# A change to a kernel

A Trainium2 kernel in Tile for eight cores. Each change is traced through the code before it is run; then its result is given, and at the end why.

## The inputs

From the reference program:

~~~python
kernel_name = 'mk_conv_attn_hybrid_d2_conv_nchw512_r4_e19f9f'
~~~

The reference program's inputs, by name, type and shape, before any split over the cores:

~~~text
x: bfloat16 [16, 128, 16, 16]
L0_conv_Wq: bfloat16 [128, 128, 3, 3]
L0_conv_Wk: bfloat16 [128, 128, 3, 3]
L0_conv_Wv: bfloat16 [128, 128, 3, 3]
L0_conv_Wc: bfloat16 [128, 128, 3, 3]
L0_conv_gamma: bfloat16 [128]
L0_conv_beta: bfloat16 [128]
L1_attn_wq_s: bfloat16 [128, 128]
L1_attn_wk_s: bfloat16 [128, 128]
L1_attn_wv_r: bfloat16 [128, 32]
L1_attn_wq_r: bfloat16 [128, 128]
L1_attn_wk_ret: bfloat16 [16, 16]
L1_attn_w_out: bfloat16 [128, 128]
L1_ffn_Wg: bfloat16 [128, 8]
L1_ffn_W1: bfloat16 [8, 128, 512]
L1_ffn_W2: bfloat16 [8, 512, 128]
~~~

## The kernel

This version passes the check below. Parts that the changes do not touch are left out, as marked.

~~~python
import numpy as np
import ml_dtypes
from contextlib import ExitStack
from concourse import mybir
import concourse.bass as bass
from concourse.libnrt import PhysicalAddress, get_dma_mask_from_physical, logical_to_physical_core_id
BF = mybir.dt.bfloat16
F32 = mybir.dt.float32
U32 = mybir.dt.uint32
ACT = mybir.ActivationFunctionType
ALU = mybir.AluOpType
AX = mybir.AxisListType
# ... lines 13 to 18 stand in the diff
    p = np.arange(128)
    ident = np.eye(128)
    center = np.eye(128) - 1.0 / 128
    ones = np.full((128, 128), 1.0 / 128)
    maskneg = np.where((p[:, None] % 8) == (p[None, :] // 16), 0.0, -1e30)
    block = ((p[:, None] // 16) == (p[None, :] // 16)).astype(np.float64)
    rep = ((p[:, None] % 16) == (p[None, :] % 16)).astype(np.float64) * (p[:, None] < 16)
    c = np.concatenate([ident, center, ones, maskneg, block, rep], axis=1).astype(ml_dtypes.bfloat16)
    nl = (p // 8) % 2
    g = [(nl == n).astype(np.float32)[:, None] / (64 * 512) * np.ones((1, 128), np.float32) for n in range(2)]
    g.append(np.tile(np.arange(8, dtype=np.float32)[None], (128, 1)))
    g.append((p % 32 == 16).astype(np.float32)[:, None])
    return c, np.ascontiguousarray(np.concatenate(g, axis=1).astype(np.float32))
def kernel(tc, ins, outs):
    nc = tc.nc
    out = outs[0]
    x = ins["x"]
    cnp, gnp = _consts()
    cten = nc.inline_tensor(cnp, name="kconst_bf")
    gten = nc.inline_tensor(gnp, name="kconst_g")
    with ExitStack() as es:
        msched = es.enter_context(ExitStack())
        msched.enter_context(tc.manual_schedule())
        sb = es.enter_context(tc.sbuf_pool(name="sb", bufs=1))
        es0 = es.enter_context(ExitStack())
        ps0 = es0.enter_context(tc.psum_pool(name="ps0", bufs=8))
        warm = sb.tile([128, 512], BF, name="warm")
        nc.vector.memset(warm[:].bitcast(U32), 0)
        pid = nc.sync.partition_id()
        pidv = nc.vector.partition_id()
        pidp = nc.gpsimd.partition_id()
        def psP(shape, dt=F32):
            return ps0.tile(shape, dt, name="psP", tag="P", bufs=8)
        cst = sb.tile([128, 6, 128], BF, name="cst")
        xl = sb.tile([128, 16, 4, 16], BF, name="xl")
        wn = [sb.tile([128, 128, 9], BF, name=f"wn{i}") for i in range(4)]
        G = sb.tile([128, 265], F32, name="G")
        wsrc = [ins[w].rearrange("o i a b -> o (i a b)") for w in ("L0_conv_Wq", "L0_conv_Wk", "L0_conv_Wv", "L0_conv_Wc")]
        def wload(eng, i):
            eng.dma_start(out=wn[i][:].rearrange("p a b -> p (a b)"), in_=wsrc[i])
        nc.scalar.dma_start(out=cst[:].rearrange("p a b -> p (a b)")[:, 0:128], in_=cten[:, 0:128])
        wload(nc.scalar, 0)
        nc.scalar.preload_act_table_set("natural_log_exp_and_others")
        start = nc.s_assert_within(nc.sync.snap(2 * pid - 1 + (pid == 0) - (pid == 7)), 0, 12, skip_runtime_bounds_check_because=WHY)
        nc.sync.dma_start(out=xl[:], in_=x.rearrange("n c h w -> c n h w")[:, :, bass.ds(start, 4), :])
        wload(nc.sync, 1)
        wload(nc.sync, 2)
        nc.sync.dma_start(out=cst[:].rearrange("p a b -> p (a b)")[:, 128:768], in_=cten[:, 128:768])
        wqs = sb.tile([128, 8, 16], BF, name="wqs")
# ... lines 68 to 71 left out
        xo = sb.tile([128, 2, 256], BF, name="xo")
        nc.sync.dma_start(out=xo[:], in_=x.rearrange("n c h w -> c n (h w)")[:, bass.ds(2 * pid, 2), :])
        wqr = sb.tile([128, 128], BF, name="wqr")
        wvr = sb.tile([128, 32], BF, name="wvr")
        wout = sb.tile([128, 128], BF, name="wout")
        wkr = sb.tile([16, 16], BF, name="wkr")
        gb = sb.tile([128, 2], BF, name="gb")
        wg = sb.tile([128, 8], BF, name="wg")
        pn = sb.tile([128, 16, 6, 18], BF, name="pn")
        pv = sb.tile([128, 6, 18, 16], BF, name="pv")
        nc.vector.memset(pn[:].rearrange("p a b c -> p (a b c)").bitcast(U32), 0)
        nc.gpsimd.memset(pv[:].rearrange("p a b c -> p (a b c)").bitcast(U32), 0)
        eps5 = sb.tile([128, 1], F32, name="eps5")
        nc.vector.memset(eps5[:], 1e-5)
        nhalf = sb.tile([128, 2], F32, name="nhalf")
        nc.vector.memset(nhalf[:], -0.5)
        rv = nc.s_assert_within(nc.vector.snap(1 + (pidv == 0) - (pidv == 7)), 0, 2, skip_runtime_bounds_check_because=WHY)
        rp = nc.s_assert_within(nc.gpsimd.snap(1 + (pidp == 0) - (pidp == 7)), 0, 2, skip_runtime_bounds_check_because=WHY)
        imk = [[sb.tile([128, 18, 16], BF, name=f"im{b}{k}") for k in range(3)] for b in range(2)]
        ev = sb.tile([128, 16, 256], BF, name="ev")
        wqp = sb.tile([128, 8, 32], BF, name="wqp")
        wkp = sb.tile([128, 8, 32], BF, name="wkp")
        rva = [sb.tile([128, 2, 33], BF, name=f"rva{b}") for b in range(2)]
        wcat = sb.tile([128, 160], BF, name="wcat")
# ... lines 96 to 98 left out
        nc.gpsimd.dma_start(out=G[:], in_=gten[:, :])
        for b in range(2):
            for k in range(3):
                nc.gpsimd.memset(imk[b][k][:].rearrange("p b c -> p (b c)").bitcast(U32), 0)
# ... lines 103 to 105 left out
        nc.sync.dma_start(out=wout[:], in_=ins["L1_attn_w_out"][:, :])
        nc.sync.dma_start(out=wg[:], in_=ins["L1_ffn_Wg"][:, :])
        w1 = sb.tile([128, 8, 512], BF, name="w1")
        w2 = sb.tile([128, 8, 4, 128], BF, name="w2")
        for q in range(2):
            s = slice(4 * q, 4 * q + 4)
            nc.sync.dma_start(out=w1[:, s, :], in_=ins["L1_ffn_W1"].rearrange("e d f -> d e f")[:, s, :])
            nc.sync.dma_start(out=w2[:, s, :, :], in_=ins["L1_ffn_W2"].rearrange("e (p k) d -> p e k d", k=4)[:, s, :, :])
        nc.gpsimd.memset(wqp[:].rearrange("p a b -> p (a b)").bitcast(U32), 0)
        nc.gpsimd.memset(wkp[:].rearrange("p a b -> p (a b)").bitcast(U32), 0)
        for b in range(2):
            nc.gpsimd.memset(rva[b][:], 1.0)
        nc.gpsimd.tensor_copy(wcat[:, 128:144], wvr[:, 16:32])
        nc.gpsimd.tensor_tensor(wcat[:, 144:160], wvr[:, 0:16], wvr[:, 16:32], ALU.subtract)
        nc.gpsimd.tensor_copy(wqp[:, :, 0:16], wqs[:])
        nc.gpsimd.tensor_copy(wkp[:, :, 0:16], wks[:])
        nc.gpsimd.memset(ev[:].rearrange("p a b -> p (a b)").bitcast(U32), 0)
# ... lines 123 to 126 left out
        ones16 = G[:, 264:265]
        nm = sb.tile([128, 2, 4, 32], BF, name="nm")
        nc.gpsimd.memset(nm[:].rearrange("p a b c -> p (a b c)").bitcast(U32), 0)
        ident = cst[:, 0, :]
# ... lines 131 to 135 left out
        iota = G[:, 256:264]
        wpd = psP([128, 512])
        def dummy(n, m=512, pd=wpd):
            for _ in range(n):
                nc.tensor.matmul(pd[:, 0:m], warm[:, 0:128], warm[:, 0:m], start=True, stop=True)
        wt = [[sb.tile([128, 5 - z, 128], BF, name=f"wt{i}{z}") for z in range(2)] for i in range(4)]
        def tap(w, t):
            return w[t // 5][:, t % 5, :]
        def wtrans_pe(i):
            pts = [psP([128, 5 - z, 128], BF) for z in range(2)]
            for t in range(9):
                nc.tensor.transpose(pts[t // 5][:, t % 5, :], wn[i][:, :, t], ident)
# ... lines 148 to 154 left out
        def gram():
            pg = psP([128, 2, 128])
            for z, w in enumerate((wqs, wks)):
                nc.tensor.matmul(pg[:, z, :], w[:].rearrange("p a b -> p (a b)"), w[:].rearrange("p a b -> p (a b)"), start=True, stop=True)
            nc.vector.tensor_tensor(gk[:], pg[:], bmask.unsqueeze(1).to_broadcast([128, 2, 128]), ALU.mult)
        def conv_qk(i):
            p = psP([128, 16, 2, 16])
            for t in range(9):
                if i == 1 and t == 5:
                    gram()
                kh, kw = t // 3, t % 3
                nc.tensor.matmul(p[:], tap(wt[i], t), pn[:, :, 1 + kh:3 + kh, kw:kw + 16], start=(t == 0), stop=(t == 8))
# ... lines 167 to 169 left out
        nc.scalar.copy(wt[0][0][:], pt0[0][:])
        nc.vector.tensor_copy(wt[0][1][:], pt0[1][:])
        nc.vector.tensor_copy(pn[:, :, bass.ds(rv, 4), 1:17], xl[:])
        dummy(3)
        pq = conv_qk(0)
        pt1 = wtrans_pe(1)
        nc.scalar.copy(wt[1][0][:], pt1[0][:])
        nc.vector.tensor_copy(wt[1][1][:], pt1[1][:])
        pt2 = wtrans_pe(2)
        q_ = sb.tile([128, 4, 128], BF, name="q_")
        nc.scalar.activation(q_[:].rearrange("c a (n x) -> c a n x", x=8), pq.rearrange("c n (a x) -> c a n x", x=8), ACT.Copy, scale=float(1.0 / np.sqrt(128.0)))
        pk = conv_qk(1)
        nc.vector.tensor_copy(wt[2][1][:], pt2[1][:])
        nc.scalar.copy(wt[2][0][:], pt2[0][:])
        pg2 = psP([128, 2, 128])
# ... lines 185 to 188 left out
        nc.scalar.copy(k_[:].rearrange("c a (x n) -> c (a x) n", x=8), pk.rearrange("c n w -> c w n"))
        pvt = [psP([128, 2, 128]) for _ in range(2)]
        def conv_v(a):
            r, h = a // 2, a % 2
            for t in range(9):
                kh, kw = t // 3, t % 3
                nc.tensor.matmul(pvt[r][:, h, :], pv[:, 1 + r + kh, kw + 8 * h:kw + 8 * h + 8, :].rearrange("c w n -> c (w n)"), tap(wt[2], t), start=(t == 0), stop=(t == 8))
        conv_v(0)
        pS = [psP([128, 2, 128]) for _ in range(2)]
        for a in range(4):
            nc.tensor.matmul(pS[a // 2][:, a % 2, :], ident, mneg, start=True, stop=False)
# ... lines 200 to 202 left out
        pg3 = psP([128, 2, 128])
# ... lines 204 to 207 left out
        E = [sb.tile([128, 2, 128], BF, name=f"E{r}") for r in range(2)]
        ssum = [sb.tile([128, 2], F32, name=f"ssum{r}") for r in range(2)]
        rs = [sb.tile([128, 2], F32, name=f"rs{r}") for r in range(2)]
# ... lines 211 to 213 left out
        for r in range(2):
            nc.vector.tensor_reduce(nmax[r][:], pS[r][:], AX.X, ALU.max, negate=True)
        for r in range(2):
            for h in range(2):
                nc.scalar.activation(E[r][:, h, :], pS[r][:, h, :], ACT.Exp, bias=nmax[r][:, h:h + 1], accum_out=ssum[r][:, h:h + 1])
        nc.vector.tensor_copy(vt[0][:], pvt[0][:])
        gq = sb.tile([128, 128], F32, name="gq")
        nc.vector.tensor_copy(gq[:], pg3[:, 1])
        nc.vector.scalar_tensor_tensor(gr[:], pg3[:, 0], 1.0, gq[:], ALU.mult, ALU.mult, accum_out=gs[:])
        nc.vector.tensor_copy(vt[1][:], pvt[1][:])
        pK = psP([128, 16])
        nc.tensor.matmul(pK[:], rep, wkr[:], start=True, stop=True)
        pE = [psP([128, 2, 128], BF) for _ in range(2)]
        pV = [psP([128, 2, 128]) for _ in range(2)]
        for r in range(2):
            for h in range(2):
                nc.tensor.transpose(pE[r][:, h, :], E[r][:, h, :], ident)
        pg4 = psP([1, 128])
        nc.tensor.matmul(pg4[:], gs[:], bmf[:], start=True, stop=True)
        nc.vector.tensor_copy(ET[0][:], pE[0][:])
        nc.scalar.copy(ET[1][:], pE[1][:])
        for r in range(2):
            nc.vector.reciprocal(rs[r][:], ssum[r][:])
            for h in range(2):
                nc.tensor.matmul(pV[r][:, h, :], ET[r][:, h, :], vt[r][:, h, :], start=True, stop=True)
        nc.vector.tensor_tensor(a2a[:, 0:2], pV[0][:], rs[0][:].unsqueeze(2).to_broadcast([128, 2, 128]), ALU.mult)
        for h in range(2):
            nc.scalar.activation(a2a[:, 2 + h, :], pV[1][:, h, :], ACT.Copy, scale=rs[1][:, h:h + 1])
        y = sb.tile([128, 512], BF, name="y")
        with tc.collective(replica_groups=GROUPS, shared_outs=[y[:]], sems=1) as cc:
            (rsem,) = cc.sems
            inc = cc.remote_dma_broadcast_einops(y[:], a2a[:].rearrange("p a b -> p (a b)"), remote_sem=rsem, rearrange="R (S a) f -> S (R a) f")
            cc.wait_inc(rsem, inc, acquire=[y[:]])
        cc = es.enter_context(tc.collective(replica_groups=GROUPS, shared_outs=[ev[:]], sems=3))
        nc.vector.tensor_scalar(gl[:], pg4[:], 200.0, 0.0, ALU.is_lt, ALU.add, accum_out=gc[:])
        wkb = sb.tile([128, 8, 16], BF, name="wkb")
        nc.vector.tensor_tensor(wkb[:], bmask.rearrange("p (a b) -> p a b", a=8), pK[:].unsqueeze(1).to_broadcast([128, 8, 16]), ALU.mult)
        pt3 = wtrans_pe(3)
        nc.scalar.copy(wt[3][0][:], pt3[0][:])
        nc.scalar.copy(wt[3][1][:], pt3[1][:])
        pW = psP([128, 2, 128], BF)
        nc.tensor.transpose(pW[:, 0, :], wkb[:].rearrange("p a b -> p (a b)"), ident)
        nc.tensor.transpose(pW[:, 1, :], wqr[:], ident)
        wTT = sb.tile([128, 2, 128], BF, name="wTT")
        nc.vector.tensor_copy(wTT[:], pW[:])
        pU = psP([128, 128])
        nc.tensor.matmul(pU[:], wTT[:, 1, :], wTT[:, 0, :], start=True, stop=True)
        nc.scalar.copy(wcat[:, 0:128], pU[:])
        safe = nc.values_load(gc[0:1, 0:1].bitcast(mybir.dt.int32), min_val=0, max_val=COUNT, skip_runtime_bounds_check_because="it counts 128 comparisons")
        es0.close()
        msched.close()
        def rest(exact, es):
            msched = es.enter_context(ExitStack())
            msched.enter_context(tc.manual_schedule())
            sb = es.enter_context(tc.sbuf_pool(name="sb1", bufs=1))
            wk = es.enter_context(tc.sbuf_pool(name="wk", bufs=2))
# ... lines 270 to 293 stand in the diff
            rstd = sb.tile([128, 2], F32, name="rstd")
            nc.scalar.activation(rstd[:], var[:], ACT.Ln, bias=eps5[:], scale=-1.0)
            nc.scalar.activation(rstd[:], rstd[:], ACT.Exp, scale=-0.5)
            z_ = [sb.tile([128, 16, 16], F32, name=f"z{n}") for n in range(2)]
            nc.vector.tensor_scalar(z_[0][:].rearrange("c a b -> c (a b)"), pT[:, 0].rearrange("c R r h x -> c (R r h x)"), mm[:, 0, 0:1], None, ALU.subtract)
            sc = sb.tile([128, 2], F32, name="sc")
            nc.vector.tensor_scalar(sc[:], rstd[:], gbf[:, 0:1], None, ALU.mult)
            nc.vector.tensor_scalar(z_[1][:].rearrange("c a b -> c (a b)"), pT[:, 1].rearrange("c R r h x -> c (R r h x)"), mm[:, 1, 0:1], None, ALU.subtract)
            for n in range(2):
                nc.scalar.activation(imk[n][1][:, 1:17, :], z_[n][:], ACT.Relu, bias=gbf[:, 1:2], scale=sc[:, n:n + 1])
                nc.vector.tensor_copy(imk[n][0][:, 1:17, 1:16], imk[n][1][:, 1:17, 0:15])
                nc.vector.tensor_copy(imk[n][2][:, 1:17, 0:15], imk[n][1][:, 1:17, 1:16])
            t1 = [sb.tile([128, 128], F32, name=f"t1{v}") for v in range(4)]
            mv1 = [sb.tile([128, 2, 2], F32, name=f"mv1{b}") for b in range(2)]
            rst1 = [sb.tile([128, 2], F32, name=f"rst1{b}") for b in range(2)]
            nmr = [sb.tile([128, 1], F32, name=f"nmr{b}") for b in range(2)]
            xt1 = [sb.tile([128, 128], BF, name=f"xt1{v}") for v in range(4)]
            xn1 = [sb.tile([128, 256], BF, name=f"xn1{b}") for b in range(2)]
            sqt = [[sb.tile([128, 2, 128], BF, name=f"sq{b}{i}") for i in range(2)] for b in range(2)]
            skt = [sb.tile([128, 2, 256], BF, name=f"sk{b}") for b in range(2)]
            u = [sb.tile([128, 2, 8, 16], F32, name=f"u{b}") for b in range(2)]
# ... lines 315 to 350 stand in the diff
                else:
                    nc.vector.tensor_scalar(sqt[b][i][:], pq[:, :, i * 128:(i + 1) * 128], 0.25, None, ALU.mult)
            def k_ev(b, pk):
                nc.vector.tensor_copy(skt[b][:], pk[:])
            def guard(b):
                if exact:
                    nc.vector.tensor_scalar(skt[b][:], skt[b][:], ones16, None, ALU.add)
                    for i in range(2):
                        for p in range(2):
                            pm = psA([128, 2, 2, 256])
                            for g in range(2):
                                for k in range(2):
                                    o = 64 * p + 32 * k
                                    nc.tensor.matmul(pm[:, k, g, :], sqt[b][i][o:o + 16, g, :], skt[b][o:o + 16, g, :], start=True, stop=True)
                            nc.vector.tensor_reduce(nm[:, :, 2 * p:2 * p + 2, 16].rearrange("q g k -> q k g"), pm[:], AX.X, ALU.max, negate=True)
                        pn_ = psA([128, 2, 128], BF)
                        for g in range(2):
# ... lines 368 to 534 stand in the diff
                evb = ev[:].rearrange("p (m b) f -> p b m f", b=2)[:, b]
                rsem = cc.sems[z]
                for arm in tc.SwitchCoreId(engines=[mybir.EngineType.Pool], n=128):
                    me = arm.logical % 8
                    base = arm.logical - me
                    tgt = PhysicalAddress.from_phys(logical_to_physical_core_id(base), arm.pa.node_id)
                    if me != 0:
                        mask = get_dma_mask_from_physical(arm.pa.phys, tgt.phys)
                        cc.remote_dma(ev[:, 2 * me + b, ks], t3[b][:, ks], remote_sem=rsem, pid=tgt.pnc, routing_id=tgt.rid, dma_engine_mask=mask)
                    else:
                        tot = 0
                        for m in range(1, 8):
                            tot += bin(get_dma_mask_from_physical(logical_to_physical_core_id(base + m), tgt.phys)).count("1")
                        if z == 0:
                            cc.wait_entry_barrier(synchronizes=[ev[:]])
                        cc.wait_inc(rsem, tot, acquire=[evb[:, :, ks]])
                if z != 1:
# ... lines 552 to 559 stand in the diff
            stats1(1)
            rsqrt1(0)
# ... lines 562 to 668 stand in the diff
        with branch.Else():
            with ExitStack() as arm:
                rest(True, arm)
~~~

## The check

Each version is built for the chip and then run in the instruction-level simulator with its race detector on. The run must end, and the outputs must be finite and agree with the reference within bounds. A version can fail by a data race, a semaphore race, a deadlock, NaN or inf, wrong values, a read of memory that it has not written, or a refusal by the build. The simulator fills memory that was never written with NaN and refuses most reads of bytes that still belong to an earlier tile. Tile gives a tile its slot at its first write; tiles of one tag take their slots in the order in which the code first writes them, while other ready work may be reordered; a deadlock over slots is found when the kernel is built.

## Change 1, to the kernel above

~~~diff
--- before.py
+++ after.py
@@ -13,6 +13,19 @@
 GROUPS = [list(range(8))]
 COUNT = int(np.float32(128).view(np.int32))
 WHY = "the core index is in range(8), so the clamped row is in range"
+ORDER = (
+    "sim 0 0, sim 0 1, exp 0 0, T1b, pu 0, xn11, exp 0 1, rva 0, qk1k, u 0, retr 0 0, sk1, sim 1 1, retr 0 1, exp 1 1, sim 1 0, pr 0, rsm 0, qk1q, red 0, "
+    "pu 1, o2 0, exp 1 0, d1 0, sq1 0, rva 1, sq1 1, sim 2 0, th 0, u 1, sim 3 0, w0 0, exp 2 0, retr 1 0, o1 0, retr 1 1, ob 0, exp 3 0, retr 2 0, rsm 1, "
+    "pr 1, sim 2 1, o2 1, red 1, T 0, sim 3 1, exp 2 1, d1 1, ao 0, X 0, t2 0, exp 3 1, retr 2 1, bn 0, tb 0, ag 0, rsm 2, pr 2, th 1, rs 0, o2 2, red 2, "
+    "w0 1, load, d1 2, xt 0, o1 1, G 0, ob 1, retr 3 0, xn 0, th 2, T 1, retr 3 1, w0 2, ao 1, up 1, o1 2, pr 3, rsm 3, X 1, up 3, red 3, silu 1, t2 1, d1 "
+    "3, L 0, o2 3, tb 1, bn 1, ob 2, th 3, ag 1, silu 3, down 1, Lc 0, w0 3, re 1, mx 0, o1 3, T 2, rs 1, up 2, dd 0, mi 0, ao 2, tw 0, ob 3, up 0, id 0, "
+    "xt 1, silu 2, cw 0, T 3, X 2, G 1, down 3, silu 0, ao 3, t2 2, X 3, xn 1, bn 2, tb 2, L 1, t2 3, up 4, ag 2, Lc 1, bn 3, tb 3, up 6, re 2, mx 1, ag 3, "
+    "silu 4, comb 1, rs 2, mi 1, re 3, dd 1, down 0, comb 3, id 1, rs 3, tw 1, xt 2, silu 6, up 7, comb 0, cw 1, G 2, xt 3, down 4, xn 2, silu 7, G 3, up "
+    "9, xn 3, L 2, comb 4, down 2, silu 9, Lc 2, up 14, mx 2, comb 2, L 3, mi 2, down 7, dd 2, silu 14, Lc 3, id 2, mx 3, up 13, mi 3, dd 3, comb 7, id 3, "
+    "down 6, tw 2, tw 3, silu 13, cw 2, up 8, comb 6, down 9, silu 8, up 15, cw 3, comb 9, down 13, silu 15, up 10, down 8, silu 10, comb 13, up 11, comb "
+    "8, down 15, silu 11, up 5, comb 15, down 10, silu 5, down 11, comb 10, up 12, comb 11, down 5, silu 12, tot 2, comb 5, down 14, fin 2, down 12, comb "
+    "14, tot 1, comb 12, tot 0, fin 1, tot 3, fin 0, fin 3 "
+)
 def input_shard_spec():
     return {}
 def _consts():
@@ -270,24 +283,34 @@
             ps = es.enter_context(tc.psum_pool(name="ps", bufs=2, reuse_waits="tile"))
             def psA(shape, dt=F32):
                 return ps.tile(shape, dt, name="psA", tag="A", bufs=2)
-            def psC(shape, dt=F32):
-                return ps.tile(shape, dt, name="psC", tag="C", bufs=4)
+            def psR(shape, dt=F32):
+                return ps.tile(shape, dt, name="psR", tag="R", bufs=2)
+            bankP = ps.tile([128, 2, 256], F32, name="bankP", tag="P", bufs=1)
+            bankM = ps.tile([128, 4, 128], F32, name="bankM", tag="M", bufs=1)
+            turn = {"P": 0, "M": 0}
+            def psP():
+                turn["P"] += 1
+                return bankP[:, turn["P"] % 2]
+            def psM(dt=F32):
+                turn["M"] += 1
+                r = bankM[:, turn["M"] % 4]
+                return r if dt == F32 else r.bitcast(BF)
             e2 = sb.tile([128, 2], F32, name="e2")
-            pT = psC([128, 2, 8, 2, 2, 8], BF)
-            pdm = psC([128, 512])
+            pT = psR([128, 2, 8, 2, 2, 8], BF)
+            pdm = psR([128, 512])
             dummy(3, pd=pdm)
             ysq = sb.tile([128, 512], BF, name="ysq")
             nc.vector.tensor_reduce(e2[:, 0:1], y[:], AX.X, ALU.add)
             nc.scalar.activation(ysq[:], y[:], ACT.Square, accum_out=e2[:, 1:2])
             for a in range(4):
                 nc.tensor.transpose(pT[:, :, :, a // 2, a % 2, :].rearrange("c n R x -> c R n x"), y[:, a * 128:(a + 1) * 128], ident)
-            pG = psC([128, 2, 2])
+            pG = psM()[:, 0:4].rearrange("p (a b) -> p a b", a=2)
             dummy(2, pd=pdm)
             for n in range(2):
                 nc.tensor.matmul(pG[:, n, :], G[:, n * 128:(n + 1) * 128], e2[:], start=True, stop=True)
             dummy(6, pd=pdm)
             mm = sb.tile([128, 2, 2], F32, name="mm")
-            nc.vector.tensor_copy(mm[:], pG[:])
+            nc.vector.tensor_copy(mm[:], pG)
             var = sb.tile([128, 2], F32, name="var")
             for n in range(2):
                 nc.vector.scalar_tensor_tensor(var[:, n:n + 1], mm[:, n, 0:1], mm[:, n, 0:1], mm[:, n, 1:2], ALU.mult, ALU.subtract)
@@ -315,36 +338,37 @@
             X = {}
             def xconv(v):
                 b, i = v // 2, v % 2
-                X[v] = (psA if b == 0 else psC)([128, 128])
-                nc.tensor.matmul(X[v][:], xo[:, b, 128 * i:128 * i + 128], ident, start=True, stop=False)
+                X[v] = psA([128, 128])[:] if b == 0 else psP()[:, 0:128]
+                nc.tensor.matmul(X[v], xo[:, b, 128 * i:128 * i + 128], ident, start=True, stop=False)
                 for n, t in enumerate((1, 4, 7, 0, 3, 6, 2, 5, 8)):
                     kh, kw = t // 3, t % 3
-                    nc.tensor.matmul(X[v][:], imk[b][kw][:, kh + 8 * i:kh + 8 * i + 8, :].rearrange("c h w -> c (h w)"), tap(wt[3], t), start=False, stop=(n == 8))
+                    nc.tensor.matmul(X[v], imk[b][kw][:, kh + 8 * i:kh + 8 * i + 8, :].rearrange("c h w -> c (h w)"), tap(wt[3], t), start=False, stop=(n == 8))
             def stats1(v):
                 b, i = v // 2, v % 2
                 st = wk.tile([128, 6], F32, name="st1")
-                nc.vector.bn_stats(st[:], X[v][:])
+                nc.vector.bn_stats(st[:], X[v])
                 nc.vector.bn_aggr(mv1[b][:, i, :], st[:])
             def rsqrt1(b):
                 nc.scalar.activation(rst1[b][:], mv1[b][:, :, 1], ACT.Ln, bias=eps5[:])
                 nc.scalar.activation(rst1[b][:], rst1[b][:], ACT.Exp, scale=-0.5)
             def norm1(b):
                 nc.vector.scalar_tensor_tensor(nmr[b][:], mv1[b][:, 1, 0:1], -1.0, rst1[b][:, 1:2], ALU.mult, ALU.mult)
-                nc.vector.tensor_scalar(xt1[2 * b][:], X[2 * b][:], mv1[b][:, 0, 0:1], rst1[b][:, 0:1], ALU.subtract, ALU.mult)
-                nc.scalar.activation(xt1[2 * b + 1][:], X[2 * b + 1][:], ACT.Identity, bias=nmr[b][:], scale=rst1[b][:, 1:2])
+                nc.vector.tensor_scalar(xt1[2 * b][:], X[2 * b], mv1[b][:, 0, 0:1], rst1[b][:, 0:1], ALU.subtract, ALU.mult)
+                nc.scalar.activation(xt1[2 * b + 1][:], X[2 * b + 1], ACT.Identity, bias=nmr[b][:], scale=rst1[b][:, 1:2])
             def trans1(b):
-                p = psC([128, 2, 128], BF)
+                p = psM(BF).rearrange("p (a b) -> p a b", a=2)
                 for i in range(2):
                     nc.tensor.transpose(p[:, i], xt1[2 * b + i][:], ident)
-                nc.vector.tensor_copy(xn1[b][:], p[:].rearrange("c a b -> c (a b)"))
+                return p
+            def xn1_ev(b, p):
+                nc.vector.tensor_copy(xn1[b][:], p.rearrange("c a b -> c (a b)"))
             def keep1(v):
-                nc.scalar.copy(t1[v][:], X[v][:])
-            def qk_pe(b):
-                pq, pk = psC([128, 2, 256]), psC([128, 2, 256])
-                for w, p in ((wkp, pk), (wqp, pq)):
-                    for g in range(2):
-                        nc.tensor.matmul(p[:, g], w[:, 4 * g:4 * g + 4, :].rearrange("p a b -> p (a b)"), xn1[b][:], start=True, stop=True)
-                return pq, pk
+                nc.scalar.copy(t1[v][:], X[v])
+            def qk_pe(b, w):
+                p = psR([128, 2, 256])
+                for g in range(2):
+                    nc.tensor.matmul(p[:, g], w[:, 4 * g:4 * g + 4, :].rearrange("p a b -> p (a b)"), xn1[b][:], start=True, stop=True)
+                return p
             def q_ev(b, i, pq, act):
                 if act:
                     nc.scalar.activation(sqt[b][i][:], pq[:, :, i * 128:(i + 1) * 128], ACT.Copy, scale=0.25)
@@ -368,167 +392,187 @@
                             nc.tensor.transpose(pn_[:, g, :], nm[:, g].rearrange("p a b -> p (a b)"), ident)
                         nc.vector.tensor_tensor(sqt[b][i][:], sqt[b][i][:], pn_[:], ALU.add)
             def u_pe(b):
-                p = psC([128, 2, 256])
+                p, r = psP().rearrange("p (a b) -> p a b", a=2), psM()[:, 0:64].rearrange("p (a b) -> p a b", a=2)
                 for k in range(2):
-                    nc.tensor.matmul(p[:, k, 0:160], xn1[b][:, k * 128:(k + 1) * 128], wcat[:], start=True, stop=True)
-                return p
+                    nc.tensor.matmul(p[:, k], xn1[b][:, k * 128:(k + 1) * 128], wcat[:, 0:128], start=True, stop=True)
+                for k in range(2):
+                    nc.tensor.matmul(r[:, k], xn1[b][:, k * 128:(k + 1) * 128], wcat[:, 128:160], start=True, stop=True)
+                return p, r
+            def rv_ev(b, p):
+                nc.vector.tensor_copy(rva[b][:, :, 0:32], p[1])
             def u_ev(b, p):
-                nc.vector.tensor_copy(rva[b][:, :, 0:32], p[:, :, 128:160])
-                nc.vector.tensor_copy(u[b][:].rearrange("p a b c -> p a (b c)"), p[:, :, 0:128])
-            Es, Rs = {}, {}
-            T = [{} for _ in range(4)]
-            def sim(v, p):
+                nc.vector.tensor_copy(u[b][:].rearrange("p a b c -> p a (b c)"), p[0])
+            Z = {}
+            t2 = [sb.tile([128, 128], F32, name=f"t2{v}") for v in range(4)]
+            t2b = [sb.tile([128, 128], BF, name=f"t2b{v}") for v in range(4)]
+            xn2 = [sb.tile([128, 128], BF, name=f"xn2{v}") for v in range(4)]
+            cws = [sb.tile([128, 8], F32, name=f"cw{v}") for v in range(4)]
+            prod = [sb.tile([128, 8, 128], BF, name=f"prod{v}") for v in range(4)]
+            t3 = [sb.tile([128, 256], BF, name=f"t3{b}") for b in range(2)]
+            outv = out.rearrange("n c h w -> c n (h w)")
+            EXPS = 2
+            def tmp(key, v, shape, dt=F32, bufs=4):
+                Z[key, v] = wk.tile(shape, dt, name=key, bufs=bufs)
+                return Z[key, v]
+            def o_sim(v, p):
                 b, i = v // 2, v % 2
-                pa = psA([128, 2, 2, 2, 128])
+                pa = Z["pa", v, p] = psA([128, 2, 2, 2, 128])
                 for g in range(2):
                     for j in range(2):
                         for k in range(2):
                             o = 64 * p + 32 * k
                             nc.tensor.matmul(pa[:, k, g, j, :], skt[b][o:o + 32, g, j * 128:(j + 1) * 128], sqt[b][i][o:o + 32, g, :], start=True, stop=True)
-                Ea = wk.tile([128, 2, 2, 2, 128], BF, name="Ea", bufs=8)
-                nc.scalar.activation(Ea[:], pa[:], ACT.Exp)
-                Es[v, p] = Ea
-            def retr(v, p):
+            def o_exp(v, p):
+                Ea = Z["E", v, p] = wk.tile([128, 2, 2, 2, 128], BF, name="Ea", bufs=8)
+                nc.scalar.activation(Ea[:], Z["pa", v, p][:], ACT.Exp)
+            def o_retr(v, p):
                 b = v // 2
                 if p == 0:
-                    Rs[v] = psC([128, 8, 33])
+                    Z["R", v] = psR([128, 8, 33])
                 for g in range(2):
                     for k in range(2):
                         h = 4 * g + 2 * p + k
                         for j in range(2):
-                            nc.tensor.matmul(Rs[v][:, h, :], Es[v, p][:, k, g, j, :], rva[b][:, j, :], start=(j == 0), stop=(j == 1))
-            def tail_a(v):
-                R = Rs[v]
-                pr = wk.tile([128, 8, 16], F32, name="pr")
-                rsm = wk.tile([128, 8], F32, name="rsm", bufs=3)
-                dd = wk.tile([128, 8], F32, name="dd", bufs=3)
-                nc.vector.tensor_tensor(pr[:], R[:, :, 16:32], u[v // 2][:, v % 2], ALU.mult)
-                nc.vector.reciprocal(rsm[:], R[:, :, 32])
-                nc.vector.tensor_reduce(dd[:], pr[:], AX.X, ALU.add)
-                if True:
-                    nc.vector.scalar_tensor_tensor(dd[:], dd[:], -0.25, rsm[:], ALU.mult, ALU.mult)
+                            nc.tensor.matmul(Z["R", v][:, h, :], Z["E", v, p][:, k, g, j, :], rva[b][:, j, :], start=(j == 0), stop=(j == 1))
+            def o_pr(v):
+                nc.vector.tensor_tensor(tmp("pr", v, [128, 8, 16])[:], Z["R", v][:, :, 16:32], u[v // 2][:, v % 2], ALU.mult)
+            def o_rsm(v):
+                nc.vector.reciprocal(tmp("rsm", v, [128, 8])[:], Z["R", v][:, :, 32])
+            def o_red(v):
+                nc.vector.tensor_reduce(tmp("dd", v, [128, 8])[:], Z["pr", v][:], AX.X, ALU.add)
+            def o_d1(v):
+                dd = Z["dd", v]
+                if v < EXPS:
+                    nc.vector.scalar_tensor_tensor(dd[:], dd[:], -0.25, Z["rsm", v][:], ALU.mult, ALU.mult)
                     nc.vector.tensor_scalar(dd[:], dd[:], 80.0, None, ALU.min)
                 else:
-                    nc.vector.tensor_tensor(dd[:], dd[:], rsm[:], ALU.mult)
-                o2 = wk.tile([128, 8, 16], F32, name="o2", bufs=3)
-                nc.vector.tensor_tensor(o2[:], R[:, :, 0:16], rsm[:].unsqueeze(2).to_broadcast([128, 8, 16]), ALU.mult)
-                T[v].update(rsm=rsm, dd=dd, o2=o2)
-            def tail_act(v):
-                th = wk.tile([128, 8], F32, name="th")
-                if True:
-                    nc.scalar.activation(th[:], T[v]["dd"][:], ACT.Exp)
+                    nc.vector.tensor_tensor(dd[:], dd[:], Z["rsm", v][:], ALU.mult)
+            def o_o2(v):
+                nc.vector.tensor_tensor(tmp("o2", v, [128, 8, 16])[:], Z["R", v][:, :, 0:16], Z["rsm", v][:].unsqueeze(2).to_broadcast([128, 8, 16]), ALU.mult)
+            def o_th(v):
+                th = tmp("th", v, [128, 8])
+                if v < EXPS:
+                    nc.scalar.activation(th[:], Z["dd", v][:], ACT.Exp)
                 else:
-                    nc.scalar.activation(th[:], T[v]["dd"][:], ACT.Tanh, scale=0.125)
-                T[v]["th"] = th
-            def tail_b(v):
-                R, th, rsm = Rs[v], T[v]["th"], T[v]["rsm"]
-                w0 = wk.tile([128, 8], F32, name="w0")
-                if True:
+                    nc.scalar.activation(th[:], Z["dd", v][:], ACT.Tanh, scale=0.125)
+            def o_w0(v):
+                th, w0 = Z["th", v], tmp("w0", v, [128, 8])
+                if v < EXPS:
                     nc.vector.tensor_scalar(th[:], th[:], 1.0, None, ALU.add)
                     nc.vector.reciprocal(th[:], th[:])
-                    nc.vector.tensor_tensor(w0[:], th[:], rsm[:], ALU.mult)
                 else:
                     nc.vector.tensor_scalar(th[:], th[:], 0.5, 0.5, ALU.mult, ALU.add)
-                    nc.vector.tensor_tensor(w0[:], th[:], rsm[:], ALU.mult)
-                o1 = wk.tile([128, 8, 16], F32, name="o1")
-                nc.vector.tensor_tensor(o1[:], R[:, :, 16:32], w0[:].unsqueeze(2).to_broadcast([128, 8, 16]), ALU.mult)
-                ob = wk.tile([128, 128], BF, name="ob")
-                nc.vector.tensor_tensor(ob[:].rearrange("p (h c) -> p h c", h=8), o1[:], T[v]["o2"][:], ALU.add)
-                T[v]["ob"] = ob
-            aos, xn2, cws = {}, {}, {}
-            def tail_c(v, eng=None):
-                pO = psC([128, 128], BF)
-                nc.tensor.transpose(pO[:], T[v]["ob"][:], ident)
-                aos[v] = sb.tile([128, 128], BF, name=f"ao{v}")
-                (eng or nc.vector.tensor_copy)(aos[v][:], pO[:])
-            t2 = [sb.tile([128, 128], F32, name=f"t2{v}") for v in range(4)]
-            def tail_e(v):
-                pX = psC([128, 128])
-                st = wk.tile([128, 6], F32, name="st")
-                mv = wk.tile([128, 2], F32, name="mv")
-                nc.tensor.matmul(pX[:], aos[v][:], wout[:], start=True, stop=True)
-                nc.vector.tensor_tensor(t2[v][:], pX[:], t1[v][:], ALU.add)
-                nc.vector.bn_stats(st[:], t2[v][:])
-                nc.vector.bn_aggr(mv[:], st[:])
-                rst = wk.tile([128, 1], F32, name="rst2")
-                T[v].update(mv=mv, rst=rst)
-            def tail_rs(v):
-                rst, mv = T[v]["rst"], T[v]["mv"]
-                nc.scalar.activation(rst[:], mv[:, 1:2], ACT.Ln, bias=eps5[:])
-                nc.scalar.activation(rst[:], rst[:], ACT.Exp, scale=-0.5)
-            def tail_f(v):
-                xt = wk.tile([128, 128], BF, name="xt")
-                nc.vector.tensor_scalar(xt[:], t2[v][:], T[v]["mv"][:, 0:1], T[v]["rst"][:], ALU.subtract, ALU.mult)
-                T[v]["xt"] = xt
+                nc.vector.tensor_tensor(w0[:], th[:], Z["rsm", v][:], ALU.mult)
+            def o_o1(v):
+                nc.vector.tensor_tensor(tmp("o1", v, [128, 8, 16])[:], Z["R", v][:, :, 16:32], Z["w0", v][:].unsqueeze(2).to_broadcast([128, 8, 16]), ALU.mult)
+            def o_ob(v):
+                nc.vector.tensor_tensor(tmp("ob", v, [128, 8, 16], BF)[:], Z["o1", v][:], Z["o2", v][:], ALU.add)
+            def o_T(v):
+                Z["pO", v] = psM(BF)[:, 0:128]
+                nc.tensor.transpose(Z["pO", v], Z["ob", v][:].rearrange("p h c -> p (h c)"), ident)
+            def o_ao(v):
+                nc.vector.tensor_copy(tmp("ao", v, [128, 128], BF)[:], Z["pO", v])
+            def o_X(v):
+                Z["pX", v] = psM()
+                nc.tensor.matmul(Z["pX", v], Z["ao", v][:], wout[:], start=True, stop=True)
+            def o_t2(v):
+                nc.vector.tensor_tensor(t2[v][:], Z["pX", v], t1[v][:], ALU.add)
+            def o_tb(v):
                 nc.gpsimd.tensor_copy(t2b[v][:], t2[v][:])
-            def tail_g(v, eng=None):
-                pXT = psC([128, 128], BF)
-                nc.tensor.transpose(pXT[:], T[v]["xt"][:], ident)
-                xn2[v] = sb.tile([128, 128], BF, name=f"xn2{v}")
-                (eng or nc.vector.tensor_copy)(xn2[v][:], pXT[:])
-            def router_a(v):
-                pL = psC([128, 8])
-                nc.tensor.matmul(pL[:], xn2[v][:], wg[:], start=True, stop=True)
-                L = wk.tile([128, 8], F32, name="L")
-                nc.vector.tensor_copy(L[:], pL[:])
-                srt = wk.tile([128, 8], F32, name="srt")
-                idx = wk.tile([128, 8], U32, name="idx")
-                nc.vector.max(srt[:], L[:])
-                d12 = wk.tile([128, 1], F32, name="d12")
-                nc.vector.tensor_tensor(d12[:], srt[:, 0:1], srt[:, 1:2], ALU.subtract)
-                nc.vector.max_index(idx[:], srt[:], L[:])
-                idf = wk.tile([128, 8], F32, name="idf")
-                nc.vector.tensor_copy(idf[:], idx[:])
-                T[v].update(d12=d12, idf=idf)
-            def router_act(v):
-                tw = wk.tile([128, 1], F32, name="tw")
-                nc.scalar.activation(tw[:], T[v]["d12"][:], ACT.Tanh, scale=0.5)
-                T[v]["tw"] = tw
-            def router_b(v):
-                eng = nc.vector
-                tw, idf = T[v]["tw"], T[v]["idf"]
-                w12 = wk.tile([128, 2], F32, name="w12")
+            def o_bn(v):
+                nc.vector.bn_stats(tmp("st", v, [128, 6])[:], t2[v][:])
+            def o_ag(v):
+                nc.vector.bn_aggr(tmp("mv", v, [128, 2])[:], Z["st", v][:])
+            def o_re(v):
+                nc.vector.tensor_scalar(tmp("rst", v, [128, 1])[:], Z["mv", v][:, 1:2], 1e-5, None, ALU.add)
+            def o_rs(v):
+                if v < 1:
+                    rst = tmp("rst", v, [128, 1])
+                    nc.scalar.activation(rst[:], Z["mv", v][:, 1:2], ACT.Ln, bias=eps5[:])
+                    nc.scalar.activation(rst[:], rst[:], ACT.Exp, scale=-0.5)
+                else:
+                    nc.gpsimd.tensor_tensor(Z["rst", v][:], Z["rst", v][:], nhalf[:, 0:1], ALU.pow)
+            def o_xt(v):
+                nc.vector.tensor_scalar(tmp("xt", v, [128, 128], BF)[:], t2[v][:], Z["mv", v][:, 0:1], Z["rst", v][:], ALU.subtract, ALU.mult)
+            def o_G(v):
+                Z["pG", v] = psM(BF)[:, 0:128]
+                nc.tensor.transpose(Z["pG", v], Z["xt", v][:], ident)
+            def o_xn(v):
+                nc.vector.tensor_copy(xn2[v][:], Z["pG", v])
+            def o_L(v):
+                Z["pL", v] = psM()
+                nc.tensor.matmul(Z["pL", v][:, 0:8], xn2[v][:], wg[:], start=True, stop=True)
+            def o_Lc(v):
+                nc.vector.tensor_copy(tmp("L", v, [128, 8])[:], Z["pL", v][:, 0:8])
+            def o_mx(v):
+                nc.vector.max(tmp("srt", v, [128, 8])[:], Z["L", v][:])
+            def o_dd(v):
+                nc.vector.tensor_tensor(tmp("d12", v, [128, 1])[:], Z["srt", v][:, 0:1], Z["srt", v][:, 1:2], ALU.subtract)
+            def o_mi(v):
+                nc.vector.max_index(tmp("idx", v, [128, 8], U32)[:], Z["srt", v][:], Z["L", v][:])
+            def o_tw(v):
+                nc.scalar.activation(tmp("tw", v, [128, 1])[:], Z["d12", v][:], ACT.Tanh, scale=0.5)
+            def o_id(v):
+                (nc.gpsimd if v > 0 else nc.vector).tensor_copy(tmp("idf", v, [128, 8])[:], Z["idx", v][:])
+            def o_cw(v):
+                eng = nc.gpsimd if v > 0 else nc.vector
+                w12, c8, tw = tmp("w12", v, [128, 2]), tmp("c8", v, [128, 2, 8]), Z["tw", v]
                 eng.tensor_scalar(w12[:, 0:1], tw[:], 0.5, 0.5, ALU.mult, ALU.add)
                 eng.tensor_scalar(w12[:, 1:2], tw[:], -0.5, 0.5, ALU.mult, ALU.add)
-                c8 = wk.tile([128, 2, 8], F32, name="c8")
                 for z in range(2):
-                    eng.tensor_scalar(c8[:, z], iota, idf[:, z:z + 1], w12[:, z:z + 1], ALU.is_equal, ALU.mult)
-                cws[v] = sb.tile([128, 8], F32, name=f"cw{v}")
+                    eng.tensor_scalar(c8[:, z], iota, Z["idf", v][:, z:z + 1], w12[:, z:z + 1], ALU.is_equal, ALU.mult)
                 eng.tensor_tensor(cws[v][:], c8[:, 0], c8[:, 1], ALU.add)
-            hs_, po_ = {}, {}
-            prod = [sb.tile([128, 8, 128], BF, name=f"prod{v}") for v in range(4)]
-            t2b = [sb.tile([128, 128], BF, name=f"t2b{v}") for v in range(4)]
-            pF = {}
-            t3 = [sb.tile([128, 256], BF, name=f"t3{b}") for b in range(2)]
-            outv = out.rearrange("n c h w -> c n (h w)")
-            def up(s):
+            def o_load():
+                nc.scalar.preload_act_table_set("silu_and_others")
+            def o_up(s):
                 v, e0 = s // 4, 2 * (s % 4)
-                pa = psA([128, 2, 4, 128])
+                pa = Z["pu", s] = psA([128, 2, 4, 128])
                 for e in range(2):
                     for f in range(4):
                         nc.tensor.matmul(pa[:, e, f, :], w1[:, e0 + e, :].rearrange("p (a k) -> p k a", k=4)[:, f, :], xn2[v][:], start=True, stop=True)
-                hs = wk.tile([128, 2, 4, 128], BF, name="hs", bufs=3)
-                nc.scalar.activation(hs[:], pa[:], ACT.Silu)
-                hs_[s] = hs
-            def down(s):
-                v, e0 = s // 4, 2 * (s % 4)
-                po = psC([128, 2, 128])
+            def o_silu(s):
+                Z["hs", s] = wk.tile([128, 2, 4, 128], BF, name="hs", bufs=4)
+                nc.scalar.activation(Z["hs", s][:], Z["pu", s][:], ACT.Silu)
+            def o_down(s):
+                e0 = 2 * (s % 4)
+                Z["po", s] = psP().rearrange("p (a b) -> p a b", a=2)
                 for e in range(2):
                     for f in range(4):
-                        nc.tensor.matmul(po[:, e, :], hs_[s][:, e, f, :], w2[:, e0 + e, f, :], start=(f == 0), stop=(f == 3))
-                po_[s] = po
-            def comb(s):
+                        nc.tensor.matmul(Z["po", s][:, e], Z["hs", s][:, e, f, :], w2[:, e0 + e, f, :], start=(f == 0), stop=(f == 3))
+            def o_comb(s):
                 v, e0 = s // 4, 2 * (s % 4)
-                nc.vector.tensor_tensor(prod[v][:, e0:e0 + 2], po_[s][:], cws[v][:, e0:e0 + 2].unsqueeze(2).to_broadcast([128, 2, 128]), ALU.mult)
-            def total(v, e0, e1):
-                if e0 == 0:
-                    pF[v] = psC([128, 128])
-                    nc.tensor.matmul(pF[v][:], t2b[v][:], ident, start=True, stop=False)
-                for e in range(e0, e1):
-                    nc.tensor.matmul(pF[v][:], prod[v][:, e], ident, start=False, stop=(e == 7))
-            def finish(v):
+                nc.vector.tensor_tensor(prod[v][:, e0:e0 + 2], Z["po", s], cws[v][:, e0:e0 + 2].unsqueeze(2).to_broadcast([128, 2, 128]), ALU.mult)
+            def o_tot(v):
+                Z["pF", v] = psM()
+                nc.tensor.matmul(Z["pF", v], t2b[v][:], ident, start=True, stop=False)
+                for e in range(8):
+                    nc.tensor.matmul(Z["pF", v], prod[v][:, e], ident, start=False, stop=(e == 7))
+            def o_fin(v):
                 b, ks = v // 2, slice(128 * (v % 2), 128 * (v % 2) + 128)
-                nc.vector.tensor_copy(t3[b][:, ks], pF[v][:])
+                nc.vector.tensor_copy(t3[b][:, ks], Z["pF", v])
+                if v > 0:
+                    gather(v - 1)
+            def o_T1b():
+                Z["t1b"] = trans1(1)
+            def o_xn11():
+                xn1_ev(1, Z["t1b"])
+            def o_qk1k():
+                Z["k1"] = qk_pe(1, wkp)
+            def o_qk1q():
+                Z["q1"] = qk_pe(1, wqp)
+            def o_sk1():
+                k_ev(1, Z["k1"])
+            def o_sq1(i):
+                q_ev(1, i, Z["q1"], False)
+                Z["sq"] = Z.get("sq", 0) + 1
+                if Z["sq"] == 2:
+                    guard(1)
+            def o_pu(b):
+                Z["pu0", b] = u_pe(b)
+            def o_rva(b):
+                rv_ev(b, Z["pu0", b])
+            def o_u(b):
+                u_ev(b, Z["pu0", b])
             def gather(z):
                 b = 0 if z == 0 else 1
                 ks = (slice(0, 256), slice(0, 128), slice(128, 256))[z]
@@ -552,8 +596,6 @@
                     ov = outv.rearrange("c (m b) f -> c b m f", b=2)[:, b]
                     nc.sync.dma_start(out=ov[:, 0], in_=t3[b][:])
                     nc.sync.dma_start(out=ov[:, 1:8], in_=evb[:, 1:8])
-            msched.close()
-            msched.enter_context(tc.manual_schedule(engines={mybir.EngineType.Activation, mybir.EngineType.SP}))
             for v in range(4):
                 xconv(v)
             stats1(0)
@@ -562,107 +604,22 @@
             norm1(0)
             stats1(2)
             stats1(3)
-            trans1(0)
+            p0 = trans1(0)
+            xn1_ev(0, p0)
             for v in range(4):
                 keep1(v)
             rsqrt1(1)
-            qk0 = qk_pe(0)
-            k_ev(0, qk0[1])
-            q_ev(0, 0, qk0[0], True)
-            q_ev(0, 1, qk0[0], True)
+            k0 = qk_pe(0, wkp)
+            q0 = qk_pe(0, wqp)
+            k_ev(0, k0)
+            q_ev(0, 0, q0, True)
+            q_ev(0, 1, q0, True)
             guard(0)
             norm1(1)
-            sim(0, 0)
-            trans1(1)
-            sim(0, 1)
-            qk1 = qk_pe(1)
-            sim(1, 0)
-            k_ev(1, qk1[1])
-            q_ev(1, 0, qk1[0], False)
-            sim(1, 1)
-            pu0 = u_pe(0)
-            u_ev(0, pu0)
-            q_ev(1, 1, qk1[0], False)
-            guard(1)
-            sim(2, 0)
-            retr(0, 0)
-            retr(0, 1)
-            tail_a(0)
-            tail_act(0)
-            sim(2, 1)
-            pu1 = u_pe(1)
-            u_ev(1, pu1)
-            tail_b(0)
-            retr(1, 0)
-            retr(1, 1)
-            sim(3, 0)
-            tail_c(0)
-            tail_e(0)
-            tail_a(1)
-            tail_act(1)
-            sim(3, 1)
-            tail_b(1)
-            retr(2, 0)
-            retr(2, 1)
-            tail_rs(0)
-            tail_c(1)
-            tail_e(1)
-            tail_a(2)
-            tail_act(2)
-            tail_f(0)
-            tail_b(2)
-            retr(3, 0)
-            retr(3, 1)
-            tail_rs(1)
-            tail_c(2)
-            tail_e(2)
-            tail_a(3)
-            tail_act(3)
-            tail_b(3)
-            tail_g(0)
-            tail_rs(2)
-            tail_c(3)
-            tail_e(3)
-            tail_rs(3)
-            up(0)
-            router_a(0)
-            up(1)
-            router_act(0)
-            tail_f(1)
-            tail_g(1)
-            router_b(0)
-            tail_f(2)
-            tail_g(2)
-            tail_f(3)
-            tail_g(3)
-            for s in range(2, 16):
-                up(s)
-                if s in (4, 8, 12):
-                    router_a(s // 4)
-                down(s - 2)
-                comb(s - 2)
-                if s in (5, 9, 13):
-                    router_act(s // 4)
-                    router_b(s // 4)
-                if s == 7:
-                    total(0, 0, 8)
-                    finish(0)
-                if s == 10:
-                    total(1, 0, 8)
-                    finish(1)
-                    gather(0)
-                if s == 14:
-                    total(2, 0, 8)
-                    finish(2)
-                    gather(1)
-            down(14)
-            comb(14)
-            down(15)
-            total(3, 0, 6)
-            comb(15)
-            total(3, 6, 8)
-            finish(3)
-            gather(2)
+            run = {k[2:]: f for k, f in locals().items() if k.startswith("o_")}
+            steps = [w.split() for w in ORDER.split(",")]
+            for w in steps:
+                run[w[0]](*map(int, w[1:]))
         with tc.If(safe >= COUNT) as branch:
             with ExitStack() as arm:
                 rest(False, arm)
~~~

### Trace

1. Diff, in order.
- Hunk 1 adds the string `ORDER`, a list of step names with indices.
- Hunk 2 replaces PSUM tag C (4 buffers) with tag R (2), `bankP` (two 1 KiB parts) and `bankM` (four 512 B parts), handed out by `turn`. `pG` moves to `psM`.
- Hunk 3 moves `X[2]`, `X[3]` to `psP`, `trans1` to `psM(BF)`, and splits `qk_pe` by weight.
- Hunk 4 splits `u_pe` over P and M and rewrites the tails as `o_*` functions with results in `Z`; the `tmp` tiles take 4 buffers and `hs` takes 4. `o_fin` now calls `gather(v - 1)`.
- Hunk 5 drops the switch of the manual schedule to two engines only.
- Hunk 6 replaces the hand-written order by a loop over `ORDER`.

2. Does PSUM fit? Tag A holds `[128, 2, 2, 2, 128]` F32, 4096 B or two banks, times 2 = 4. R is at most 2 KiB, times 2 = 2. `bankP` is 2 KiB and `bankM` 4*128*4 = 2 KiB. The sum is 8 banks of 8. It closes exactly.

3. Does `run` hold every name? `locals()` is the outermost iterable of the comprehension, so it is evaluated in `rest`. Joined string pieces such as `"d1 "` + `"3, L 0"` give `d1 3`, `L 0`. All names used (`T1b`, `xn11`, `qk1k`, `sq1`, `load`, `id`, ...) have an `o_` function. This closes.

4. Is a part of `bankP` rewritten before it is read? The turns are `X[2]` 1, `X[3]` 0, pu 0 part 1, pu 1 part 0, then down 1, 3, 0, 4, 2, 7, 6, 9, 13, 8, 15, 10, 11, 5, 14, 12, alternating from part 1.
- First trips: `u 0` precedes `down 1`, `u 1` precedes `down 3`, `comb 1` precedes `down 0`, `comb 3` precedes `down 4`.
- Middle: `comb 7` precedes `down 9`, `comb 6` precedes `down 13`, `comb 9` precedes `down 8`.
- Last: `comb 11` precedes `down 14`, `comb 5` precedes `down 12`.

The parts are consistent.

5. The same for `bankM`, four parts. `pG` is turn 1, `trans1(0)` 2, T1b 3, pu 0 turn 4, pu 1 turn 5, T 0 6, X 0 7, G 0 8, T 1 9, X 1 10, L 0 11, T 2 12, T 3 13, X 2 14, G 1 15, X 3 16, L 1 17, G 2 18, G 3 19, L 2 20, L 3 21, tot 2 22, tot 1 23, tot 0 24, tot 3 25. Each reader comes before the write four turns later: `rva 0` before G 0, `t2 0` before L 0, `Lc 0` before G 1, `ao 3` before L 1, `t2 3` before L 2, `Lc 3` before tot 3. This closes.

6. Do two groups open in one bank clear each other's bits? The Trainium skill's PSUM page says a first matmul clears the bits of the whole bank on its quadrants, not the data. Each group (`xconv`, the `f` loop of `o_down`, the nine matmuls of `o_tot`) is issued without another group of its bank between, so no partial sum is lost. PE writes beside DVE reads in one bank lie within one tile, and such pairs are serialised.

7. Slots. In tag A the order of `exp` and `silu` equals the order of `sim` and `up`, and each allocation finds an earlier tile consumed: sim 1 1 follows exp 0 0, up 2 follows silu 1, up 12 follows silu 11. In R, `retr 1 0` comes before `o1 0`, but q1 was consumed by `sq1 1` before, so one slot is free; `retr 2 0` follows `o1 0` and `retr 3 0` follows `o1 1`. For `hs`, live tiles in program order never exceed three. hs 14 stays live long, from silu 14 to down 14; slots come from a free pool, so the other slots serve silu 10, 11, 5 and 12. No cycle is shown.

8. New operands. `o_rs` for v >= 1 uses `nc.gpsimd.tensor_tensor(..., nhalf[:, 0:1], ALU.pow)` on SBUF only; `nhalf` is set to -0.5, and `o_re` wrote `rst` before. The Trainium skill does not say whether pow is limited there. `o_id` and `o_cw` on Pool touch SBUF only. The Tanh form for v >= 2 gives 0.5*tanh(0.125 d)+0.5, the same sigmoid as 1/(1+exp(-0.25 d)). No wrong value appears here.

9. Are the products complete before the sums? tot 2 needs comb 8 to 11, the last being comb 11, before it. tot 1 needs 4 to 7, the last comb 5, before. tot 0 needs 0 to 3, before. tot 3 needs 12 to 15, the last comb 12, before. This closes.

10. Does each `gather` find its `t3`? `ORDER` ends with `fin 2`, ..., `fin 1, tot 3, fin 0, fin 3`. `o_fin` writes `t3[b][:, ks]` for its own v, then `if v > 0: gather(v - 1)`.
- fin 2 writes `t3[1][:, 0:128]` and calls `gather(1)`, whose `ks` is `slice(0, 128)` with b = 1. Covered.
- fin 1 writes `t3[0][:, 128:256]` and calls `gather(0)`: b = 0, `ks = slice(0, 256)`. It sends `t3[b][:, ks]`, all 256 columns.
- Columns 0:128 of `t3[0]` are written only by fin 0, two entries later.
- fin 3 writes `t3[1][:, 128:256]` and calls `gather(2)` with `slice(128, 256)`. Covered.

The removed code had `finish(0)` at s = 7, `finish(1)` at s = 10 and only then `gather(0)`; the new list inverts fin 0 and fin 1.

11. Could Tile order the later write before the read? Dependencies follow code order, so fin 0's copy becomes a write after the read by `cc.remote_dma` and waits for it. `t3` is a fresh tile of `sb1` with no memset. On cores with `me != 0` the remote DMA therefore reads 128 columns per partition that nothing wrote. On core 0, `out=ov[:, 0], in_=t3[b][:]` in the same call reads the same bytes. Both arms of the branch share this order, and no timing avoids it.

12. Remaining place: `wait_entry_barrier` stands only under `z == 0`, and `gather(1)` is now issued before `gather(0)`, so core 0 waits on semaphore 1 before its barrier. What the barrier demands of the builder is not printed, so a refusal or a hang there is possible but not established.

13. Weighing. The read of `t3[0][:, 0:128]` before fin 0 is certain on every schedule. The barrier order is only possible. The forecast is a read of memory never written, in `gather(0)` called from fin 1.

Verdict before the run: it reads memory that it has not written, or goes out of bounds (chance of passing: 4 in 100).

### Result

The version read memory that it had not written, or went out of bounds.

~~~text
concourse.bass_interp.WorkerFailure: Worker process crashed during simulation: 1 (exit code 1), 2 (exit code 1), 3 (exit code 1), 4 (exit code 1), 5 (exit code 1), 6 (exit code 1), 7 (exit code 1), 8 (exit code 1)
Worker 1 raised RuntimeError: Attempt to read data for sbuf tensor t30_529 (id: 129) accessed memory that's partially uninitialized
(The other workers' errors are in this exception's `raised`, and on stderr.)
~~~

## Trying a fix

Steps 10 and 11 found it: t30_529 is t3 with b = 0, and gather(0), called from fin 1, reads columns 0:128 before fin 0. The repair puts fin 0 first; moving fin 2 behind fin 1 also answers step 12, the barrier order.

~~~diff
--- before.py
+++ after.py
@@ -24,6 +24,6 @@
     "9, xn 3, L 2, comb 4, down 2, silu 9, Lc 2, up 14, mx 2, comb 2, L 3, mi 2, down 7, dd 2, silu 14, Lc 3, id 2, mx 3, up 13, mi 3, dd 3, comb 7, id 3, "
     "down 6, tw 2, tw 3, silu 13, cw 2, up 8, comb 6, down 9, silu 8, up 15, cw 3, comb 9, down 13, silu 15, up 10, down 8, silu 10, comb 13, up 11, comb "
-    "8, down 15, silu 11, up 5, comb 15, down 10, silu 5, down 11, comb 10, up 12, comb 11, down 5, silu 12, tot 2, comb 5, down 14, fin 2, down 12, comb "
-    "14, tot 1, comb 12, tot 0, fin 1, tot 3, fin 0, fin 3 "
+    "8, down 15, silu 11, up 5, comb 15, down 10, silu 5, down 11, comb 10, up 12, comb 11, down 5, silu 12, tot 2, comb 5, down 14, down 12, comb "
+    "14, tot 1, comb 12, tot 0, fin 0, fin 1, tot 3, fin 2, fin 3 "
 )
 def input_shard_spec():
~~~

Each gather now follows the writes of all the columns it sends, and the gathers run 0, 1, 2 as in the passing version, with the barrier first. The four tot steps take bankM turns 22 to 25, four different parts, so the later fin 2 still reads its own sum. No tile or space is added. The remaining risk is a race or wrong value in the rewritten steps that the early stop hid. Chance of passing: 86 in 100.

The patched version passed the check.

The pass confirms that moving fin 0 ahead of fin 1 ends the unwritten read; the patched version was not run on a chip. It cures the fault. The second move, fin 2 behind tot 3, was tested only together with the first, so a need for it is not proven. It gives up the early issue of fin 2 and `gather(1)`, before `down 12`. By the code, exchanging only `fin 0` and `fin 1` would also put every writer of `t3[0]` before `gather(0)`; that was not run.

## Why change 1 failed

The check's rule decides: a `remote_dma` or `dma_start` read of SBUF memory never written is refused, and program order fixes which write a read can see. Before the change `gather` was a call of its own in the hand-written order, so its place did not hang on the index of one finish step.

A chip would give wrong outputs: by the code, half of `t3[0]` would go out as leftover SBUF bytes in place of results. Not run there.

The trace in hindsight. The forecast was right, and step 10 decided it; step 11 rightly rules out rescue by reordering.

Too loose: step 12, "core 0 waits on semaphore 1 before its barrier", if it means a wait in `gather(1)` itself. `cc.wait_inc` only declares a coming count and executes nothing by default; later accesses of the `acquire` bytes wait. For `gather(1)` the branch `if z != 1` gives no output DMA, so on core 0 nothing in that call waits on semaphore 1.

The patched version does not have the inverted order of the gathers: `gather(0)` comes first. Whether the inversion alone would fail was not run.

The pass of the patched version settles the doubt about `ALU.pow` on Pool in step 8 for build and simulator.

To carry over. When a hand-fixed step sequence is replaced by a reordered list, check each step that triggers a send by its own index, such as `gather(v - 1)` in `o_fin`: every writer of the sent slice must stand earlier in the list.
